# A change to a kernel

A Trainium2 kernel in Tile for eight cores. Each change is traced through the code before it is run; then its result is given, and at the end why.

## The inputs

From the reference program:

~~~python
kernel_name = 'mk_conv_preact_d1_conv_nchw64_8447ec'
_drawn_inputs = setup_float32
def setup_float32(seed: int = 0):
    np.random.seed(seed)
    _w = jnp.asarray
    def _rec_inputs():
        import jax
        import jax.numpy as jnp
        _gk = jax.random.key(0)
        x = -0.0009438 + 1 * jax.random.normal(jax.random.fold_in(_gk, 1), (2, 64, 96, 96), jnp.float32)
        return x
    x = _rec_inputs()
    def _L0_conv_setup():
        import jax, jax.numpy as jnp
        import numpy as np
        C = 64
        def conv1x1(x, w, b):
            return jnp.einsum('bchw,oc->bohw', x, w) + b[None, :, None, None]
        key = jax.random.key(0)
        ks = jax.random.split(key, 7)
        B, H, W = (2, 96, 96)
        s = 1.0 / np.sqrt(C)
        return {'frame': jax.random.normal(ks[0], (B, C, H, W), dtype=jnp.float32), 'theta_w': jax.random.uniform(ks[1], (C, C), jnp.float32, -s, s), 'theta_b': jax.random.uniform(ks[2], (C,), jnp.float32, -s, s), 'phi_w': jax.random.uniform(ks[3], (C, C), jnp.float32, -s, s), 'phi_b': jax.random.uniform(ks[4], (C,), jnp.float32, -s, s), 'W_w': jax.random.uniform(ks[5], (C, C), jnp.float32, -s, s), 'W_b': jax.random.uniform(ks[6], (C,), jnp.float32, -s, s)}
    _L0_conv_all = _L0_conv_setup()
    _L0_conv_in = {k: v for k, v in _L0_conv_all.items() if k in ('theta_w', 'theta_b', 'phi_w', 'phi_b', 'W_w', 'W_b', )}
    del _L0_conv_all
    return {
        "x": x,
        "L0_conv_theta_w": _L0_conv_in["theta_w"],
        "L0_conv_theta_b": _L0_conv_in["theta_b"],
        "L0_conv_phi_w": _L0_conv_in["phi_w"],
        "L0_conv_phi_b": _L0_conv_in["phi_b"],
        "L0_conv_W_w": _L0_conv_in["W_w"],
        "L0_conv_W_b": _L0_conv_in["W_b"],
    }
def setup_float32(seed=0):
    import zlib
    import numpy as np
    out = dict(_drawn_inputs(seed))
    spreads = {}
    factors = {}
    for name, (base, spread) in spreads.items():
        noise = np.random.default_rng([zlib.crc32(name.encode()), seed]).standard_normal(out[name].shape)
        drawn = base * np.exp(spread * noise) if base else spread * noise
        out[name] = jnp.asarray(drawn.astype(out[name].dtype))
    for name, factor in factors.items():
        out[name] = (out[name] * factor).astype(out[name].dtype)
    return out
def setup_inputs():
    return {k: jnp.asarray(v).astype(jnp.bfloat16) for k, v in setup_float32(0).items()}
~~~

## The kernel

This version passes the check below.

~~~python
from concourse import bass, mybir
from concourse.libnrt import (
    PhysicalAddress,
    get_dma_mask_from_physical,
    logical_to_physical_core_id,
)
FP32 = mybir.dt.float32
BF16 = mybir.dt.bfloat16
I32 = mybir.dt.int32
ACT = mybir.ActivationFunctionType
ALU = mybir.AluOpType
AX = mybir.AxisListType
PE = mybir.EngineType.PE
ACTE = mybir.EngineType.Activation
DVE = mybir.EngineType.DVE
POOL = mybir.EngineType.Pool
SP = mybir.EngineType.SP
NB = 2
C = 64
N = 9216
HN = N // 2
NQ = N // 8
HQ = NQ // 2
NG = NQ // 128
STAGES = [(0, 8 * k, 8) for k in range(9)] + [(1, 8 * k, 8) for k in range(3)] + [
    (1, 24 + 4 * k, 4) for k in range(11)] + [(1, 68 + 2 * k, 2) for k in range(2)]
EPS = 1e-5
LIMIT = 1e30
NE = 7
NQUAD = 2 * N // 512
PIECES = [[(0, 512), (512, 1536), (1536, 3072), (3072, 4608)]] + [
    [(0, 1536), (1536, 3072), (3072, 4608)]] * (NQUAD - 2) + [[(NQ * k, NQ * (k + 1)) for k in range(4)]]
FIRST = [sum(len(p) for p in PIECES[:q]) for q in range(NQUAD + 1)]
ROW = (0, 1, 0)
def input_shard_spec():
    return {}
def kernel(tc, ins, outs):
    nc = tc.nc
    x = ins["x"]
    tw, tb = ins["L0_conv_theta_w"], ins["L0_conv_theta_b"]
    pw, pb = ins["L0_conv_phi_w"], ins["L0_conv_phi_b"]
    ww, wb = ins["L0_conv_W_w"], ins["L0_conv_W_b"]
    out = outs[0]
    xf = x.rearrange("b c h w -> b c (h w)")
    of = out.rearrange("b c h w -> b c (h w)")
    groups8 = [list(range(8))]
    with tc.sbuf_pool(name="const", bufs=1) as cp, \
         tc.sbuf_pool(name="small", bufs=3) as sp, \
         tc.sbuf_pool(name="ebuf", bufs=1) as ep, \
         tc.psum_pool(name="ps", bufs=1) as pp:
        def ctile(shape, dt, name):
            return cp.tile(shape, dt, name=name)
        xq = [ctile([128, HQ], BF16, f"xq{b}") for b in range(NB)]
        xd = [ctile([128, NQ], BF16, f"xd{b}") for b in range(NB)]
        xl = ctile([C, 8, 128], BF16, "xl")
        wts = ctile([C, 3, C], BF16, "wts")
        bia = ctile([C, 2], BF16, "bia")
        wbb = ctile([128, 1], BF16, "wbb")
        def load_q(b, rank):
            nc.sync.dma_start(out=xq[b][:],
                              in_=xf[b, :, rank * NQ:(rank + 1) * NQ].rearrange("c (h f) -> h c f", h=2))
        def load_d(b, rank, h):
            nc.sync.dma_start(out=xd[b][h * C:(h + 1) * C, :], in_=xf[b, :, rank * NQ:(rank + 1) * NQ])
        def load_l(lo, hi):
            nc.sync.dma_start(out=xl[:, lo:hi, :],
                              in_=xf[0].rearrange("c (r f) -> c r f", r=8)[:, lo:hi, 0:128])
        ri = ctile([128, 128], I32, "ri")
        ci = ctile([128, 128], I32, "ci")
        rj, cj, rk, ck = (sp.tile([128, 128], I32, name=f"bits{k}", bufs=1) for k in range(4))
        eq = ctile([128, 128], FP32, "eq")
        eq2 = ctile([128, 128], FP32, "eq2")
        gmat = ctile([128, 128], BF16, "gmat")
        cmat = ctile([128, 128], BF16, "cmat")
        idd = ctile([C, C], BF16, "idd")
        ident = ctile([128, 128], BF16, "ident")
        half = ctile([128, 1], FP32, "half")
        tbb = ctile([C, 128], BF16, "tbb")
        wT8 = ctile([C, 8, C], BF16, "wT8")
        SB = [pp.tile([128, 3, 512], FP32, name=f"S{k}") for k in range(2)]
        ZB = [pp.tile([128, 512], FP32, name=f"Z{p}") for p in range(2)]
        Z = [z[:, 0:HQ // 2] for z in ZB]
        UG = [[0, 1, 3, 6], [0, 3, 6]]
        u = [[ctile([128, 8, ((UG[b] + [NG])[k + 1] - UG[b][k]) * 128], BF16, f"u{b}{k}") for k in range(len(UG[b]))]
             for b in range(NB)]
        v = [ctile([128, 8, NG * C], BF16, f"v{b}") for b in range(NB)]
        xn = [ctile([C, NQ], BF16, f"xn{b}") for b in range(NB)]
        uo = [ctile([128, NQ], BF16, f"uo{b}") for b in range(NB)]
        vo = [ctile([128, NG * C], BF16, f"vo{b}") for b in range(NB)]
        def u_of(b, T):
            k, r = divmod(T, 8)
            i = max(i for i, g0 in enumerate(UG[b]) if g0 <= k)
            lo = (k - UG[b][i]) * 128
            return u[b][i], r, lo
        d_ = [dict() for _ in range(NB)]
        def stats_square(b):
            st = ctile([128, 4], FP32, f"st{b}")
            jk = [ctile([128, HQ], BF16, f"jk{b}{k}") for k in range(3)]
            lo = 480
            nc.gpsimd.memset(st[:, 1:2], 0.0)
            nc.scalar.activation(out=jk[0][:, 0:lo], in_=xq[b][:, 0:lo], func=ACT.Square, accum_out=st[:, 2:3])
            d_[b]["st"] = st, jk, lo
        def stats_sum(b):
            st, jk, lo = d_[b]["st"]
            nc.vector.tensor_scalar(out=jk[1][:], in0=xq[b][:], scalar1=1.0, scalar2=0.0, op0=ALU.mult, op1=ALU.add,
                                    accum_out=st[:, 0:1])
        def stats_rest(b):
            st, jk, lo = d_[b]["st"]
            nc.vector.scalar_tensor_tensor(out=jk[2][:, lo:HQ], in0=xq[b][:, lo:HQ], scalar=1.0, in1=xq[b][:, lo:HQ],
                                           op0=ALU.mult, op1=ALU.mult, accum_out=st[:, 3:4])
            al = ctile([128, 8, 4], FP32, f"stall{b}")
            with tc.collective(replica_groups=groups8, shared_outs=[al[:]], sems=1) as cc:
                inc = cc.remote_dma_broadcast_einops(al[:], st[:],
                                                     remote_sem=cc.sems[0], repeat="R p f -> S p R f")
                cc.wait_inc(cc.sems[0], inc, acquire=[al[:]])
            d_[b]["stall"] = al
        def stats_a(b):
            d = d_[b]
            mv = ctile([128, 2], FP32, f"mv{b}")
            nc.vector.reduce_sum(out=mv[:], in_=d["stall"][:].rearrange("p r (t k) -> p t r k", k=2), axis=AX.XY)
            hl = ctile([128, 2, 2], BF16, f"hl{b}")
            nc.vector.tensor_scalar(out=hl[:, 0, :], in0=mv[:], scalar1=2.0 / N, scalar2=None, op0=ALU.mult)
            nc.vector.scalar_tensor_tensor(out=hl[:, 1, :], in0=mv[:], scalar=2.0 / N, in1=hl[:, 0, :],
                                           op0=ALU.mult, op1=ALU.subtract)
            d["hl"] = hl
        def stats_b(b, ps, psc):
            hl = d_[b]["hl"]
            for k in range(2):
                nc.tensor.matmul(ps[:, 0:2], lhsT=gmat[:], rhs=hl[:, k, :], start=(k == 0), stop=(k == 1))
            for k in range(2):
                nc.tensor.matmul(psc, lhsT=cmat[:], rhs=hl[:, k, 0:1], start=(k == 0), stop=(k == 1))
        def stats_c(b, ps, psc):
            gs = ctile([128, 2], FP32, f"gs{b}")
            var = ctile([128, 1], FP32, f"var{b}")
            nc.vector.tensor_scalar(out=var[:], in0=ps[:, 0:1], scalar1=ps[:, 0:1], scalar2=ps[:, 1:2],
                                    op0=ALU.mult, op1=ALU.subtract)
            nc.vector.tensor_copy(out=gs[:, 0:1], in_=ps[:, 0:1])
            nc.vector.tensor_scalar(out=var[:], in0=var[:], scalar1=0.0, scalar2=EPS, op0=ALU.min, op1=ALU.subtract)
            nc.vector.tensor_copy(out=gs[:, 1:2], in_=psc)
            rstd = ctile([128, 1], FP32, f"rstd{b}")
            if b == 0:
                lnv = ctile([128, 1], FP32, "lnv")
                nc.scalar.activation(out=lnv[:], in_=var[:], func=ACT.Ln, scale=-1.0)
                nc.scalar.activation(out=rstd[:], in_=lnv[:], func=ACT.Exp, scale=-0.5)
            else:
                nc.vector.tensor_scalar(out=var[:], in0=var[:], scalar1=-1.0, scalar2=None, op0=ALU.mult)
                nc.gpsimd.tensor_tensor(out=rstd[:], in0=var[:], in1=half[:], op=ALU.pow)
            d_[b].update(gs=gs, rstd=rstd, xc=ctile([128, NQ], BF16, f"xc{b}"))
        def norm(b, out, in_, mean):
            nc.vector.tensor_scalar(out=out, in0=in_, scalar1=mean, scalar2=d_[b]["rstd"][0:in_.shape[0]],
                                    op0=ALU.subtract, op1=ALU.mult)
        def norm_l(lo, hi):
            nc.vector.tensor_scalar(out=xl[:, lo:hi, :], in0=xl[:, lo:hi, :], scalar1=d_[0]["gs"][0:C, 0:1],
                                    scalar2=None, op0=ALU.subtract)
        def norm_n(b, lo=0, hi=NQ):
            norm(b, d_[b]["xc"][:, lo:hi], xd[b][:, lo:hi], d_[b]["gs"][:, 1:2])
        def norm_o(b):
            norm(b, xn[b][:], xd[b][0:C, :], d_[b]["gs"][0:C, 0:1])
        def u_local(lo, hi, ps):
            w = (hi - lo) * 128
            nc.tensor.matmul(ps[:, 0:w], lhsT=mts[:], rhs=xl[:, lo:hi, :].rearrange("p a b -> p (a b)"),
                             start=True, stop=True)
            nc.vector.tensor_scalar(out=u[0][0][:, lo:hi, :], in0=ps[:, 0:w].rearrange("p (a b) -> p a b", b=128),
                                    scalar1=cst[:], scalar2=None, op0=ALU.add)
        def u_own(b, lo, hi, ps):
            nc.tensor.matmul(ps[:, 0:hi - lo], lhsT=mt0[:], rhs=xn[b][:, lo:hi], start=True, stop=True)
            nc.vector.tensor_scalar(out=uo[b][:, lo:hi], in0=ps[:, 0:hi - lo], scalar1=cst[:], scalar2=None, op0=ALU.add)
        def v_own(b, lo, hi, ps):
            w = (hi - lo) * C
            nc.tensor.matmul(ps[:, 0:w], lhsT=tbb[:], rhs=wT8[:, 0:hi - lo, :].rearrange("p a b -> p (a b)"),
                             start=True, stop=False)
            for k in range(lo, hi):
                nc.tensor.matmul(ps[:, (k - lo) * C:(k - lo + 1) * C], lhsT=xn[b][:, k * 128:(k + 1) * 128], rhs=pt0[:],
                                 start=False, stop=(k == hi - 1))
            nc.vector.tensor_copy(out=vo[b][:, lo * C:hi * C], in_=ps[:, 0:w])
        def spread(dst, src):
            with tc.collective(replica_groups=groups8, shared_outs=[dst[:]], sems=1) as cc:
                inc = cc.remote_dma_broadcast_einops(dst[:], src, remote_sem=cc.sems[0], repeat="R p f -> S p R f")
                cc.wait_inc(cc.sems[0], inc, acquire=[dst[:]])
        def spread_u(b, k):
            lo, w = UG[b][k] * 128, u[b][k].shape[2]
            spread(u[b][k], uo[b][:, lo:lo + w])
        def spread_v(b):
            spread(v[b], vo[b][:])
        junk = ctile([128, 512], BF16, "junk")
        def warm(n, w=512):
            for _ in range(n):
                nc.tensor.matmul(ZB[1][:, 0:w], lhsT=junk[:, 0:128], rhs=junk[:, 0:w], start=True, stop=True)
        free = list(range(NE))
        ebuf = {}
        sums = {}
        land = {}
        trees = {}
        vts = {}
        unread = [ctile([128, NQ], BF16, f"unread{k}") for k in range(3)]
        alltot = ctile([128, 2 * N // 128], FP32, "alltot")
        def quad(b, T):
            return ebuf[b, T // 4][1]
        def scores(q, i, again):
            b, Q = divmod(q, NQUAD // NB)
            if i == 0:
                jb = free.pop(0)
                ebuf[b, Q] = (jb, ep.tile([128, 4, NQ], BF16, name=f"e{jb}"))
            lo, hi = PIECES[q][i]
            sb = SB[(FIRST[q] + i) % 2]
            cuts = sorted({lo, hi} | set(range(lo, hi, 512)) | {c for c in range(0, 4 * NQ, NQ) if lo < c < hi})
            segs = list(zip(cuts, cuts[1:]))
            for _ in range(again):
                nc.tensor.matmul(sb[:, 0, :], lhsT=junk[:, 0:128], rhs=junk[:], start=True, stop=True)
            for c0, c1 in segs:
                bank, bc = divmod(c0 - lo, 512)
                r = ROW[bank]
                t, n0 = divmod(c0, NQ)
                ut, rk_, ulo = u_of(b, 4 * Q + t)
                nc.tensor.matmul(sb[:, bank, bc:bc + c1 - c0], lhsT=ut[r * C:(r + 1) * C, rk_, ulo:ulo + 128],
                                 rhs=d_[b]["xc"][r * C:(r + 1) * C, n0:n0 + c1 - c0], start=True, stop=True)
            kw = {}
            if q == NQUAD - 1:
                gz = len(STAGES) - 1
                kw = dict(accum_out=alone(gz)[:, i - 2:i - 1]) if i > 1 else {}
            nc.scalar.activation(out=ebuf[b, Q][1][:].rearrange("p a b -> p (a b)")[:, lo:hi],
                                 in_=sb[:].rearrange("p a b -> p (a b)")[:, 0:hi - lo], func=ACT.Exp, **kw)
        def alone(g):
            if g not in sums:
                sums[g] = sp.tile([128, STAGES[g][2]], FP32, bufs=3, name=f"sums{STAGES[g][2]}")
            return sums[g]
        def total_of(src, dst):
            w = src.shape[-1]
            buf = unread.pop(0)
            unread.append(buf)
            nc.vector.tensor_scalar(out=buf[:, 0:w], in0=src, scalar1=1.0, scalar2=0.0, op0=ALU.mult, op1=ALU.add,
                                    accum_out=dst)
        def sum_tile(g, t):
            b, T0, _ = STAGES[g]
            T = T0 + t
            total_of(quad(b, T)[:, T % 4, :], alone(g)[:, t:t + 1])
        def halve(g, t):
            b, T0, _ = STAGES[g]
            T = T0 + t
            w = NQ // 2
            tp = sp.tile([128, w], BF16, name="halves", bufs=3)
            e = quad(b, T)
            nc.gpsimd.tensor_tensor(out=tp[:], in0=e[:, T % 4, 0:w], in1=e[:, T % 4, w:2 * w], op=ALU.add)
            trees[g, t] = tp
        def sum_halves(g, t):
            total_of(trees[g, t][:], alone(g)[:, t:t + 1])
        def gather_sums(g):
            w = sums[g].shape[1]
            L = ctile([128, 8, w], FP32, f"land{g}")
            with tc.collective(replica_groups=groups8, shared_outs=[L[:]], sems=1) as cc:
                inc = cc.remote_dma_broadcast_einops(L[:], sums[g][:], remote_sem=cc.sems[0],
                                                     repeat="R p f -> S p R f")
                cc.wait_inc(cc.sems[0], inc, acquire=[L[:]])
            land[g] = L
        def norm_steps(g):
            st = {}
            b, T0, w = STAGES[g]
            k, r0 = divmod(T0, 8)
            first = T0 + b * N // 128
            def total():
                st["tot"] = alltot[:, first:first + w]
                nc.vector.reduce_sum(out=st["tot"], in_=land[g][:].rearrange("p r t -> p t r"), axis=AX.X)
            def recip():
                st["rec"] = sp.tile([128, w], FP32, name=f"rec{w}")
                nc.vector.reciprocal(out=st["rec"][:], in_=st["tot"])
            def scale():
                vts[g] = sp.tile([128, w, C], BF16, name=f"vt{w}")
                nc.vector.tensor_tensor(out=vts[g][:], in0=v[b][:, r0:r0 + w, k * C:(k + 1) * C],
                                        in1=st["rec"][:].unsqueeze(2).to_broadcast([128, w, C]), op=ALU.mult)
            return [total, recip, scale]
        def av(g, t, p):
            b, T0, _ = STAGES[g]
            T = T0 + t
            e = quad(b, T)
            w = HQ // 2
            for h in range(2):
                lo = h * HQ + p * w
                nc.tensor.matmul(ZB[p][h * C:(h + 1) * C, 0:w], lhsT=vts[g][:, t, :], rhs=e[:, T % 4, lo:lo + w],
                                 start=False, stop=(T == N // 128 - 1))
            if T % 4 == 3 and p == 1:
                free.append(ebuf[b, T // 4][0])
        mine = [[ctile([128, HQ // 2], BF16, f"mine{b}{p}") for p in range(2)] for b in range(NB)]
        every = [ctile([128, 8, HQ // 2], BF16, f"every{k}") for k in range(4)]
        def residual(b, p):
            w = HQ // 2
            nc.tensor.matmul(Z[p], lhsT=ident[:], rhs=xq[b][:, p * w:(p + 1) * w], start=True, stop=False)
        def evac(b, p, act=False):
            if act:
                nc.scalar.activation(out=mine[b][p][:], in_=Z[p], func=ACT.Identity, bias=wbd[:])
            else:
                nc.vector.tensor_scalar(out=mine[b][p][:], in0=Z[p], scalar1=wbd[:], scalar2=None, op0=ALU.add)
        def deliver(b):
            w = HQ // 2
            pieces = [(p, h) for p in range(2) for h in range(2)]
            with tc.collective(replica_groups=groups8, shared_outs=[e[:] for e in every], sems=4,
                               alternate_barrier_sems=True) as cc:
                for arm in tc.SwitchCoreId([POOL, SP], n=256):
                    rank = arm.logical % 8
                    phys = [logical_to_physical_core_id(arm.logical - rank + r, arm.node_id_4, trn_type="TRN2")
                            for r in range(8)]
                    root = PhysicalAddress.from_phys(phys[0], node_id=arm.node_id_4)
                    for k, (p, h) in enumerate(pieces):
                        rows = slice(h * C, (h + 1) * C)
                        cc.remote_dma(every[k][rows, rank, :], mine[b][p][rows, :], remote_sem=cc.sems[k],
                                      pid=root.pnc, routing_id=root.rid,
                                      dma_engine_mask=get_dma_mask_from_physical(arm.pa.phys, phys[0]))
                    if rank:
                        continue
                    due = sum(bin(get_dma_mask_from_physical(q, phys[0])).count("1") for q in phys)
                    for k, (p, h) in enumerate(pieces):
                        rows = slice(h * C, (h + 1) * C)
                        cc.wait_inc(cc.sems[k], due, acquire=[every[k][rows]])
                    for k, (p, h) in enumerate(pieces):
                        nc.sync.dma_start(
                            out=of[b].rearrange("c (r h f) -> h c r f", r=8, h=2)[h, :, :, p * w:(p + 1) * w],
                            in_=every[k][h * C:(h + 1) * C])
        with tc.manual_schedule(engines={PE, ACTE, DVE, POOL, SP}):
            nc.gpsimd.iota(ri[:], [[0, 128]], base=0, channel_multiplier=1)
            nc.gpsimd.iota(ci[:], [[1, 128]], base=0, channel_multiplier=0)
            nc.scalar.preload_act_table_set("natural_log_exp_and_others")
            for arm in tc.SwitchCoreId([SP], n=128):
                rank = arm.logical % 8
                load_q(0, rank)
                load_l(0, 2)
                load_d(0, rank, 0)
                load_q(1, rank)
                nc.sync.dma_start(out=wts[:, 2, :], in_=ww[:, :])
                load_d(0, rank, 1)
            nc.gpsimd.dma_start(out=wts[:, 0, :], in_=tw[:, :])
            nc.gpsimd.dma_start(out=wts[:, 1, :], in_=pw[:, :])
            nc.gpsimd.dma_start(out=bia[:, 1:2], in_=pb[:].rearrange("(c o) -> c o", o=1))
            load_l(2, 8)
            nc.sync.dma_start(out=bia[:, 0:1], in_=tb[:].rearrange("(c o) -> c o", o=1))
            for h in range(2):
                nc.sync.dma_start(out=wbb[h * C:(h + 1) * C, :], in_=wb[:].rearrange("(c o) -> c o", o=1))
            for arm in tc.SwitchCoreId([SP], n=128):
                rank = arm.logical % 8
                for h in range(2):
                    load_d(1, rank, h)
            nc.vector.memset(junk[:], 0.0)
            for a, b_, k in ((rj, cj, 63), (rk, ck, 62)):
                nc.vector.tensor_scalar(out=a[:], in0=ri[:], scalar1=k, scalar2=None, op0=ALU.bitwise_and)
                nc.vector.tensor_scalar(out=b_[:], in0=ci[:], scalar1=k, scalar2=None, op0=ALU.bitwise_and)
            nc.vector.tensor_tensor(out=eq[:], in0=rj[:], in1=cj[:], op=ALU.is_equal)
            nc.vector.tensor_tensor(out=eq2[:], in0=rk[:], in1=ck[:], op=ALU.is_equal)
            nc.vector.tensor_scalar(out=cmat[:], in0=eq[:], scalar1=0.5, scalar2=None, op0=ALU.mult)
            nc.vector.tensor_scalar(out=gmat[:], in0=eq2[:], scalar1=0.25, scalar2=None, op0=ALU.mult)
            nc.vector.tensor_tensor(out=idd[:], in0=ri[0:C, 0:C], in1=ci[0:C, 0:C], op=ALU.is_equal)
            stats_square(0)
            stats_sum(0)
            stats_rest(0)
            nc.vector.memset(half[:], -0.5)
            mt0 = ctile([C, 128], BF16, "mt0")
            pt0 = ctile([C, C], BF16, "pt0")
            thd = ctile([C, 2, C], BF16, "thd")
            mts = ctile([C, 128], BF16, "mts")
            cst = ctile([128, 1], FP32, "cst")
            wbd = ctile([128, 1], FP32, "wbd")
            nc.vector.tensor_copy(out=thd[:], in_=wts[:, 0, :].unsqueeze(1).to_broadcast([C, 2, C]))
            thd = thd[:].rearrange("p a b -> p (a b)")
            warm(7)
            MP = SB[1][:, 0, :]
            nc.tensor.matmul(MP[0:C, 0:128], lhsT=wts[:, 1, :], rhs=thd, start=True, stop=True)
            nc.tensor.matmul(MP[:, 128:129], lhsT=thd, rhs=bia[:, 1:2], start=True, stop=True)
            warm(1)
            stats_a(0)
            nc.vector.tensor_copy(out=mt0[:], in_=MP[0:C, 0:128])
            nc.vector.tensor_copy(out=cst[:], in_=MP[:, 128:129])
            psc = SB[0][:, 0, 0:1]
            stats_b(0, ZB[0], psc)
            nc.tensor.matmul(SB[1][0:C, 2, 0:C], lhsT=wts[:, 2, :], rhs=idd[:], start=True, stop=True)
            warm(3)
            stats_c(0, ZB[0], psc)
            nc.vector.tensor_copy(out=wT8[:, 0, :], in_=SB[1][0:C, 2, 0:C])
            nc.tensor.matmul(SB[1][0:C, 2, 0:C], lhsT=wts[:, 0, :], rhs=wT8[:, 0, :], start=True, stop=True)
            norm_l(0, 2)
            stats_square(1)
            warm(1, 224)
            nc.vector.tensor_scalar(out=mts[:], in0=mt0[:], scalar1=d_[0]["rstd"][0:C], scalar2=None, op0=ALU.mult)
            norm_n(0)
            nc.tensor.matmul(ZB[0][:, 0:128], lhsT=mts[:], rhs=xl[:, 0, :], start=True, stop=True)
            nc.scalar.activation(out=u[0][0][:, 0, :], in_=ZB[0][:, 0:128], func=ACT.Identity, bias=cst[:])
            MU = SB[1][:, 1, :]
            u_local(1, 2, MU)
            warm(1)
            norm_l(2, 4)
            nc.vector.tensor_copy(out=pt0[:], in_=SB[1][0:C, 2, 0:C])
            norm_l(4, 8)
            def setup(slot):
                if slot == 0:
                    u_local(2, 4, ZB[0])
                    stats_sum(1)
                    norm_o(0)
                    stats_rest(1)
                elif slot == 1:
                    u_local(4, 8, ZB[1])
                    nc.gpsimd.tensor_copy(out=tbb[:], in_=bia[:, 0:1].to_broadcast([C, 128]))
                    nc.gpsimd.tensor_copy(out=wT8[:, 1:8, :], in_=wT8[:, 0, :].unsqueeze(1).to_broadcast([C, 7, C]))
                elif slot == 2:
                    u_own(0, 128, 384, ZB[0])
                    spread_u(0, 1)
                    stats_a(1)
                elif slot == 3:
                    nc.vector.tensor_tensor(out=ident[:], in0=ri[:], in1=ci[:], op=ALU.is_equal)
                    u_own(0, 384, 768, ZB[1])
                elif slot == 4:
                    u_own(0, 768, NQ, ZB[0])
                    stats_b(1, ZB[1], ZB[1][:, 2:3])
                    stats_c(1, ZB[1], ZB[1][:, 2:3])
                elif slot == 5:
                    v_own(0, 0, 8, ZB[1])
                    norm_o(1)
                elif slot == 6:
                    v_own(0, 8, 9, ZB[0])
                    spread_v(0)
                elif slot == 7:
                    u_own(1, 0, 512, ZB[1])
                elif slot == 8:
                    u_own(1, 512, 1024, ZB[0])
                elif slot == 9:
                    u_own(1, 1024, NQ, ZB[1])
                    spread_u(0, 2)
                    nc.gpsimd.tensor_copy(out=wbd[:], in_=wbb[:])
                elif slot == 10:
                    v_own(1, 0, 8, ZB[0])
                elif slot == 11:
                    v_own(1, 8, 9, ZB[1])
                elif slot in (12, 13, 14):
                    warm(1)
                elif slot == 21:
                    spread_u(0, 3)
                elif slot in (27, 33, 39):
                    spread_u(1, (slot - 27) // 6)
                elif slot == 45:
                    spread_v(1)
                elif slot in (30, 31):
                    norm_n(1, (slot - 30) * HQ, (slot - 29) * HQ)
            plan = {}
            def at(when, fn, *a):
                plan.setdefault(when, []).append(lambda: fn(*a))
            def done(b, T):
                q, j = divmod(T + b * N // 128, 4)
                return FIRST[q] + min(i for i, (_, hi) in enumerate(PIECES[q]) if hi >= (j + 1) * NQ)
            TOTAL = FIRST[NQUAD]
            last = len(STAGES) - 1
            gx, gy, gz = range(last - 2, last + 1)
            for g, (b, T0, nt) in enumerate(STAGES):
                for t in range(nt):
                    w = done(b, T0 + t)
                    if g < 3:
                        w = max(w, (3 + 1.1 * t, 11 + 0.7 * t, 16.5 + 0.6 * t)[g])
                    if g == gz:
                        continue
                    if nt == 8 and g > 4 and t == 4:
                        at(w + 0.9, halve, g, t)
                        at(w + 1.93, sum_halves, g, t)
                    else:
                        at(w + 0.9, sum_tile, g, t)
                end = done(b, T0 + nt - 1) + 1
                if g < 3:
                    end = (11.7, 17, 21.8)[g]
                at(end - 0.06, gather_sums, g)
                if g < gx:
                    for f in norm_steps(g):
                        at(end + 2.3, f)
            for g, w in ((gx, TOTAL - 2.05), (gy, TOTAL), (gz, TOTAL + 1)):
                for f in norm_steps(g):
                    at(w, f)
            for g, w in ((gx, TOTAL - 0.95), (gy, TOTAL)):
                for t in range(STAGES[g][2]):
                    for p in range(2):
                        at(w, av, g, t, p)
            for p in range(2):
                for t in range(2):
                    at(TOTAL + 2, av, gz, t, p)
                at(TOTAL + 2, evac, NB - 1, p, p == 0)
            at(TOTAL + 3, deliver, NB - 1)
            queue = []
            for g in range(gx):
                b, T0, nt = STAGES[g]
                ready = (15, 20, 25)[g] if g < 3 else done(b, T0 + nt - 1) + 4
                queue += [(ready, g, t) for t in range(nt)]
            w = 12
            while queue:
                k = 0
                lag = sum(r <= w for r, _, _ in queue)
                while queue and k < (2 if w % 3 == 2 and w != 68 or w % 3 == 0 and (lag > 9 or w > 84) else 1) and queue[0][0] <= w:
                    _, g, t = queue.pop(0)
                    b, T0, _ = STAGES[g]
                    if t == 0 and T0 == 0:
                        for p in range(2):
                            at(w - (0.1 if b else 0.9), residual, b, p)
                    for p in range(2):
                        at(min(w, TOTAL - 0.97), av, g, t, p)
                    k += 1
                    if t == 7 and g == 8:
                        for p in range(2):
                            at(w + 0.1, evac, 0, p)
                        at(w + 1, deliver, 0)
                        queue = [(max(r, w + 2), *x) for r, *x in queue]
                w += 1
            def run(lim):
                for w in sorted(k for k in plan if k <= lim):
                    for f in plan.pop(w):
                        f()
            slot = 0
            for q in range(NQUAD):
                for i in range(len(PIECES[q])):
                    scores(q, i, int(2 < slot < 15 and slot not in (6, 11) or slot in (67, 68)))
                    setup(slot)
                    run(slot + 0.5)
                    slot += 1
            run(10 ** 6)
            inr = sp.tile([128, 2 * N // 128], FP32, name="inr", bufs=1)
            inr1 = sp.tile([128, 1], FP32, name="inr1", bufs=1)
            inrb = sp.tile([128, 1], BF16, name="inrb", bufs=1)
            ones = sp.tile([128, 1], BF16, name="ones", bufs=1)
            redo = sp.tile([1, 1], I32, name="redo", bufs=1)
            nc.vector.memset(ones[:], 1.0)
            nc.vector.tensor_scalar(out=inr[:], in0=alltot[:], scalar1=LIMIT, scalar2=None, op0=ALU.is_lt)
            nc.vector.tensor_reduce(out=inr1[:], in_=inr[:], axis=AX.X, op=ALU.min)
            nc.vector.tensor_copy(out=inrb[:], in_=inr1[:])
            nc.tensor.matmul(SB[0][0:1, 0, 0:1], lhsT=inrb[:], rhs=ones[:], start=True, stop=True)
            nc.vector.tensor_scalar(out=redo[:], in0=SB[0][0:1, 0, 0:1], scalar1=127.5, scalar2=None, op0=ALU.is_lt)
        again = nc.values_load(redo[0:1, 0:1], skip_runtime_bounds_check_because="only compared with zero")
        with tc.If(again > 0):
            zsum = [ep.tile([128, HN // 2], FP32, name=f"e{k}") for k in (4, 5)]
            ub = ctile([128, 128], BF16, "ub")
            mx = ctile([128, 6], FP32, "mx")
            sm = ctile([128, 6], FP32, "sm")
            nmx = ctile([128, 1], FP32, "nmx")
            tt = ctile([128, 1], FP32, "tt")
            rr = ctile([128, 1], FP32, "rr")
            vf = ctile([128, C], BF16, "vf")
            ef = [ep.tile([128, HN], BF16, name=f"e{k}") for k in range(4)]
            xr = ef[3]
            SA = SB[0]
            def raw(i):
                for j in range(3):
                    r, blk = divmod(3 * i + j, 9)
                    nc.tensor.matmul(SA[:, j, :], lhsT=ub[r * C:(r + 1) * C, :],
                                     rhs=xr[r * C:(r + 1) * C, blk * 512:(blk + 1) * 512], start=True, stop=True)
            for b in range(NB):
                for z in zsum:
                    nc.vector.memset(z[:], 0.0)
                for h in range(2):
                    nc.sync.dma_start(out=xr[h * C:(h + 1) * C, :], in_=xf[b, :, h * HN:(h + 1) * HN])
                norm(b, xr[:], xr[:], d_[b]["gs"][:, 0:1])
                vw = v[b][:].rearrange("p r f -> p (r f)")
                with tc.For_i(0, 8, 1) as r8:
                    for k in range(NG):
                        ut, _, lo = u_of(b, 8 * k)
                        uf = ut[:].rearrange("p r f -> p (r f)")
                        nc.vector.tensor_copy(out=ub[:], in_=uf[:, bass.ds(r8 * ut.shape[2] + lo, 128)])
                        for i in range(6):
                            raw(i)
                            nc.vector.reduce_max(out=mx[:, i:i + 1], in_=SA[:].rearrange("p a b -> p (a b)"), axis=AX.X)
                        nc.vector.reduce_max(out=nmx[:], in_=mx[:], axis=AX.X)
                        nc.vector.tensor_scalar(out=nmx[:], in0=nmx[:], scalar1=-1.0, scalar2=None, op0=ALU.mult)
                        for i in range(6):
                            raw(i)
                            r, off = divmod(3 * i, 9)
                            nc.scalar.activation(out=ef[r][:, off * 512:(off + 3) * 512],
                                                 in_=SA[:].rearrange("p a b -> p (a b)"), func=ACT.Exp,
                                                 bias=nmx[:], accum_out=sm[:, i:i + 1])
                        nc.vector.reduce_sum(out=tt[:], in_=sm[:], axis=AX.X)
                        nc.vector.reciprocal(out=rr[:], in_=tt[:])
                        nc.vector.tensor_scalar(out=vf[:], in0=vw[:, bass.ds(r8 * (NG * C) + k * C, C)], scalar1=rr[:],
                                                scalar2=None, op0=ALU.mult)
                        for blk in range(12):
                            zt = ZB[blk % 2][:, 0:384]
                            zs = zsum[blk // 6][:, blk % 6 * 384:(blk % 6 + 1) * 384]
                            for r in range(2):
                                nc.tensor.matmul(zt[r * C:(r + 1) * C, :], lhsT=vf[:],
                                                 rhs=ef[r][:, blk * 384:(blk + 1) * 384], start=True, stop=True)
                            nc.vector.tensor_tensor(out=zs, in0=zt, in1=zs, op=ALU.add)
                for h in range(2):
                    nc.sync.dma_start(out=ef[0][h * C:(h + 1) * C, :], in_=xf[b, :, h * HN:(h + 1) * HN])
                for k in range(2):
                    sl = slice(k * HN // 2, (k + 1) * HN // 2)
                    nc.vector.scalar_tensor_tensor(out=ef[2][:, sl], in0=zsum[k][:], scalar=wbd[:], in1=ef[0][:, sl],
                                                   op0=ALU.add, op1=ALU.add)
                for h in range(2):
                    nc.sync.dma_start(out=of[b, :, h * HN:(h + 1) * HN], in_=ef[2][h * C:(h + 1) * C, :])
~~~

## The check

Each version is built for the chip and then run in the instruction-level simulator with its race detector on. The run must end, and the outputs must be finite and agree with the reference within bounds. A version can fail by a data race, a semaphore race, a deadlock, NaN or inf, wrong values, a read of memory that it has not written, or a refusal by the build. The simulator fills memory that was never written with NaN and refuses most reads of bytes that still belong to an earlier tile. Tile gives a tile its slot at its first write; tiles of one tag take their slots in the order in which the code first writes them, while other ready work may be reordered; a deadlock over slots is found when the kernel is built.

## Change 1, to the kernel above

~~~diff
--- before.py
+++ after.py
@@ -23,7 +23,7 @@
 HQ = NQ // 2
 NG = NQ // 128
 STAGES = [(0, 8 * k, 8) for k in range(9)] + [(1, 8 * k, 8) for k in range(3)] + [
-    (1, 24 + 4 * k, 4) for k in range(11)] + [(1, 68 + 2 * k, 2) for k in range(2)]
+    (1, 24 + 4 * k, 4) for k in range(11)] + [(1, 68, 3), (1, 71, 1)]
 EPS = 1e-5
 LIMIT = 1e30
 NE = 7
@@ -215,8 +215,8 @@
                                  rhs=d_[b]["xc"][r * C:(r + 1) * C, n0:n0 + c1 - c0], start=True, stop=True)
             kw = {}
             if q == NQUAD - 1:
-                gz = len(STAGES) - 1
-                kw = dict(accum_out=alone(gz)[:, i - 2:i - 1]) if i > 1 else {}
+                gy = len(STAGES) - 2
+                kw = dict(accum_out=(alone(gy)[:, 2:3], alone(gy + 1)[:])[i - 2]) if i > 1 else {}
             nc.scalar.activation(out=ebuf[b, Q][1][:].rearrange("p a b -> p (a b)")[:, lo:hi],
                                  in_=sb[:].rearrange("p a b -> p (a b)")[:, 0:hi - lo], func=ACT.Exp, **kw)
         def alone(g):
@@ -388,8 +388,8 @@
             def setup(slot):
                 if slot == 0:
                     u_local(2, 4, ZB[0])
+                    norm_o(0)
                     stats_sum(1)
-                    norm_o(0)
                     stats_rest(1)
                 elif slot == 1:
                     u_local(4, 8, ZB[1])
@@ -448,11 +448,11 @@
                     w = done(b, T0 + t)
                     if g < 3:
                         w = max(w, (3 + 1.1 * t, 11 + 0.7 * t, 16.5 + 0.6 * t)[g])
-                    if g == gz:
+                    if g == gz or g == gy and t == 2:
                         continue
-                    if nt == 8 and g > 4 and t == 4:
+                    if nt == 8 and g > 4 and t == 4 or g == gx and t == 2:
                         at(w + 0.9, halve, g, t)
-                        at(w + 1.93, sum_halves, g, t)
+                        at(w + (1.93 if g < gx else 0.93), sum_halves, g, t)
                     else:
                         at(w + 0.9, sum_tile, g, t)
                 end = done(b, T0 + nt - 1) + 1
@@ -470,8 +470,7 @@
                     for p in range(2):
                         at(w, av, g, t, p)
             for p in range(2):
-                for t in range(2):
-                    at(TOTAL + 2, av, gz, t, p)
+                at(TOTAL + 2, av, gz, 0, p)
                 at(TOTAL + 2, evac, NB - 1, p, p == 0)
             at(TOTAL + 3, deliver, NB - 1)
             queue = []
~~~

### Trace

1. The diff, hunk by hunk:
 - `STAGES`: the last two stages go from (1,68,2),(1,70,2) to (1,68,3),(1,71,1). Tags `sums2`, `rec2`, `vt2` vanish; `sums3`, `sums1`, `rec3`, `rec1`, `vt3`, `vt1` appear.
 - `scores`: in the last quad, piece 2 accumulates into column 2 of stage gy's sums, piece 3 into the one column of stage gz's.
 - `setup` slot 0: `norm_o(0)` moves ahead of `stats_sum(1)`.
 - Plan loop: tile 2 of gy gets no DVE sum; tile 2 of gx takes the `halve`/`sum_halves` path, on tag `halves`.
 - Tail: `av(gz, ...)` issues one tile instead of two, on `ZB[0]` and `ZB[1]`.

2. Constants. The stage count is 9+3+11+2 = 25, so gx=22 is (1,64,4), gy=23 is (1,68,3), gz=24 is (1,71,1). Tiles 64..67, 68..70 and 71 cover the end of batch 1 without gap or overlap. Quads hold 4, 34 times 3, then 4 pieces: `TOTAL` = 110, `FIRST[34]` = 103, `FIRST[35]` = 106.

3. Does each sum column get exactly one writer? In quad 35 piece i is tile 68+i. For i=0 and 1 `kw` is empty, and `sum_tile(23,0)` and `sum_tile(23,1)` are planned at 106.9 and 107.9, hence after the scores of slots 107 and 108. For i=2 the tuple `(alone(gy)[:, 2:3], alone(gy + 1)[:])[0]` writes column 2 of stage 23 (tile 70). For i=3 index 1 is the [128,1] tile of stage 24 (tile 71). The `continue` skips gz wholly and gy's t=2, so there is no double write. All four columns are filled.

4. The tuple evaluates both members at i=2. Does that create something harmful? `alone(24)` calls `sp.tile` with no write; the slot comes with the first write, at i=3, into a fresh tag. The local `gy` in `scores` is assigned on the same branch that uses it. It closes.

5. DVE and ACT now write one sums tile. Is that a race? DVE writes bytes 0..3 and 4..7, ACT bytes 8..11 of each partition; the bytes are disjoint and lie in SBUF, so the PSUM collision rule does not apply. The reader is `gather_sums(23)`: end = done(1,70)+1 = 108+1 = 109, planned at 108.94, run after slot 109's scores. All three writers are traced before it, so Tile's tracked RAW edges to DVE and ACT hold. Stage 24: end = 110, at 109.94, after the loop and after slot 109's ACTIVATE.

6. Is the halving at gx in order? done(1,66) has hi >= 3456 at piece 2: 105. `halve` sits at 105.9, `sum_halves` at 105.93 since g is not below gx, and `gather_sums(22)` at 106-0.06 = 105.94. Tile 67's `sum_tile` at 105.9 is appended after the `halve`. Tiles 64 and 65 are at 103.9 and 104.9. The gather therefore follows all four column writes by a margin of 0.01 in the sort key, and 105.93 < 105.94 survives floating point.

7. Could the `halve` starve or form a cycle? Pool reads e of quad 34, written by ACT in slots 104 and 105 (columns 2304..3455), already traced. `halves` has 3 slots; earlier users are stages 5..11, each with its `sum_halves` long since traced, so a slot is released. The DVE consumer needs only this Pool add. No edge goes from an earlier instruction to this later one. Pool operands are SBUF bf16, as the engine permits. DVE and Pool may block each other over the shared port pair according to the Trainium skill's SBUF page, but that is a bounded lock.

8. The new widths downstream. w=3: `land` [128,8,3] reduces to `alltot[:, 140:143]`; w=1: [128,8,1] viewed as [128,1,8] reduces to `alltot[:, 143:144]`. 144 columns are thus all written before the final LIMIT comparison. `scale`: divmod(68,8) = (8,4) gives v rows 4:7, divmod(71,8) = (8,7) gives row 7:8, both inside 8. `rec1` broadcasts from [128,1,1] to [128,1,64].

9. Is a [128,1] fp32 broadcast legal in `gather_sums`? It sends 4 bytes per partition to `L[:, R, :]`, 4-byte aligned; each rank's 4 bytes are distinct. The Trainium skill does not set a minimum DMA size above that, only a line-rate threshold of 512 B. Every builder check on a size-1 f dimension is not printed, so a small doubt remains.

10. AV order. gx's norm steps run at 107.95 and its av at 109.05. At 110 the list holds `norm_steps(23)` first, then av for t=0,1,2 and both p; `vts[23]` has three tiles. At 111 come `norm_steps(24)`. At 112, for p=0: `av(24,0,0)`, T=71, `stop` true, then `evac`; then p=1. Each half-bank accumulates all 72 tiles before its evac. Only one tile with T%4==3 and p==1 remains for quad 35's `free.append`, as needed. `start=False` throughout continues the group opened by `residual`.

11. The slot 0 swap. `norm_o(0)` reads `xd[0]`, `gs` and `rstd` of batch 0, made in `stats_c(0)` and already used by `norm_n(0)`. It writes `xn[0]`, first read by `u_own` in slot 2. `stats_sum(1)` reads `xq[1]` and writes `jk`/`st` of batch 1. They share nothing, and `stats_rest(1)` still follows `stats_sum(1)`. Clean.

12. Space. `vt2` gave 3*256 = 768 B; `vt3` and `vt1` give 3*384 + 3*128 = 1536 B, growth 768 B plus about 200 B for sums and rec. `land` stays 96+32 = 128 B. A rough total of the large tiles is near 205000 B against about 208 KiB, several KiB clear.

13. Forecast: no fault found. The riskiest new access is ACT's write of `alone(gy)[:, 2:3]` beside DVE's columns; it closes on disjoint bytes and on `at(end - 0.06, gather_sums, g)` with end = 109. The residual doubt is the one-column collective. A pass is expected.

Verdict before the run: it passes the check (chance of passing: 88 in 100).

### Result

The version passed the check.

## Why change 1 passed

A near version read memory that it had not written, or went out of bounds:

~~~text
concourse.bass_interp.WorkerFailure: Worker process crashed during simulation: 1 (exit code 1), 2 (exit code 1), 3 (exit code 1), 4 (exit code 1), 5 (exit code 1), 8 (exit code 1)
Worker 1 raised RuntimeError: Attempt to read data for sbuf tensor sums4_4152 (id: 214) accessed memory that's potentially conflicting with
- sums4_3999 (line 224, id: 199)
~~~

From that version to this one:

~~~diff
--- before.py
+++ after.py
@@ -453,5 +453,5 @@
                     if nt == 8 and g > 4 and t == 4 or g == gx and t == 2:
                         at(w + 0.9, halve, g, t)
-                        at(w + 1.93, sum_halves, g, t)
+                        at(w + (1.93 if g < gx else 0.93), sum_halves, g, t)
                     else:
                         at(w + 0.9, sum_tile, g, t)
~~~

The place most likely to break is the new `halve`/`sum_halves` pair for tile 2 of stage gx (22, tiles 64..67). `gather_sums(22)` sends the whole `sums4` tile, so all four columns must be written by code traced earlier. `done(1, 66)` and `done(1, 67)` are both 105, so the gather's key is 106 - 0.06 = 105.94. `at(w + (1.93 if g < gx else 0.93), sum_halves, g, t)` gives 105.93. `run` sorts keys, so column 2 is written first.

The near version kept `w + 1.93`, hence 106.93: the gather is traced in slot 106's `run`, the sum in slot 107's. Column 2 is then unwritten at the send. `sums4` rotates through three slots, so those bytes still belong to an earlier tile; the message names exactly such a pair, `sums4_4152` and `sums4_3999` (likely stages 22 and 19; it does not print stages).

The eight-wide stages tolerate 1.93 because tile 4 completes at least one slot before tile 7: for stage 5, keys 35.93 against 36.94.

The deciding rule is Tile's: it takes dependencies in traced order, so a read traced before its write gets no edge to it. The check's stated slot rule turns that into a refused read. Chip behaviour: not run.

The trace in hindsight. The forecast was right. Step 6 decided it: 105.93 for `sum_halves` against 105.94 for the gather, with `sum_tile` of tile 67 at 105.9, all recounted and correct. Step 13 names ACT's write of `alone(gy)[:, 2:3]` as the riskiest access; the near version shows that step 6's 0.01 margin was at least as fragile. Step 9 rested on unprinted builder checks for the one-column collective; the pass settles that doubt for the build and the simulator. Step 12's space total was rough, and the build settles it too.

To carry over. When a reduction is split into a later-planned second half, compare its sorted plan key with the key of the collective that sends the result, for the narrowest stage as well as the wide ones.
